# A change to a kernel

A Trainium2 kernel in Tile for eight cores. Each change is traced through the code before it is run; then its result is given, and at the end why.

## The inputs

From the reference program:

~~~python
kernel_name = 'mk_seq_preln_d1_jaxref_r8_c4ad2c'
~~~

The reference program's inputs, by name, type and shape, before any split over the cores:

~~~text
L0_attn_x: bfloat16 [8, 512, 128]
L0_attn_Wq: bfloat16 [128, 16, 64]
L0_attn_bq: bfloat16 [16, 64]
L0_attn_Wk: bfloat16 [128, 16, 64]
L0_attn_bk: bfloat16 [16, 64]
L0_attn_Wv: bfloat16 [128, 16, 64]
L0_attn_bv: bfloat16 [16, 64]
L0_attn_Wo: bfloat16 [16, 64, 128]
L0_attn_bo: bfloat16 [128]
L0_attn_gamma: bfloat16 [128]
L0_attn_beta: bfloat16 [128]
L0_ffn_router_w: bfloat16 [64, 128]
L0_ffn_e_bias: bfloat16 [64]
L0_ffn_Wg: bfloat16 [64, 128, 64]
L0_ffn_Wu: bfloat16 [64, 128, 64]
L0_ffn_Wd: bfloat16 [64, 64, 128]
L0_ffn_SWg: bfloat16 [128, 128]
L0_ffn_SWu: bfloat16 [128, 128]
L0_ffn_SWd: bfloat16 [128, 128]
~~~

## The kernel

This version passes the check below.

~~~python
import concourse.bass as bass
import concourse.tile as tile
from concourse import mybir
BF = mybir.dt.bfloat16
F32 = mybir.dt.float32
FH = mybir.dt.float16
I32 = mybir.dt.int32
ALU = mybir.AluOpType
AF = mybir.ActivationFunctionType
AX = mybir.AxisListType
ET = mybir.EngineType
def input_shard_spec():
    return {"L0_attn_x": (("core_a", "core_b", "hbm"), None, None)}
def kernel(tc, ins, outs):
    nc = tc.nc
    out = outs[0]
    I = {k[3:]: v for k, v in ins.items()}
    with tc.tile_pool(name="const", bufs=1) as const, tc.tile_pool(name="work", bufs=1) as work, \
            tc.tile_pool(name="rot", bufs=2) as rot:
        body(tc, nc, I, out, const, work, rot)
def body(tc, nc, I, out, const, work, rot):
    V_, S_, P_, T_ = nc.vector, nc.scalar, nc.gpsimd, nc.tensor
    order = [None]
    def ordered(*engines):
        if order[0]:
            order[0].__exit__(None, None, None)
        order[0] = tc.manual_schedule(engines=set(engines)) if engines else None
        if engines:
            order[0].__enter__()
    ordered(ET.PE, ET.Activation, ET.DVE, ET.Pool)
    def load(name, shape, src, eng=nc.sync):
        t = const.tile(shape, BF, name=name)
        eng.dma_start(out=t[:], in_=src)
        return t
    xt = load("xt", [128, 4, 128], I["attn_x"].rearrange("b (p t) d -> p (b t) d", t=4))
    wk = load("wk", [128, 1024], I["attn_Wk"].rearrange("d h k -> d (h k)"))
    wq = load("wq", [128, 1024], I["attn_Wq"].rearrange("d h k -> d (h k)"))
    bstk = const.tile([24, 128], BF, name="bstk")
    for n, nm in enumerate(("attn_bq", "attn_bk", "attn_bv")):
        nc.sync.dma_start(out=bstk[8 * n:8 * n + 8, :], in_=I[nm].rearrange("(c h) k -> c (h k)", h=2))
    wv = load("wv", [128, 1024], I["attn_Wv"].rearrange("d h k -> d (h k)"))
    bc = {}
    for nm, n in (("attn_bo", 128), ("attn_beta", 128), ("attn_gamma", 128), ("ffn_e_bias", 64)):
        bc[nm] = load("bc_" + nm, [128, n], I[nm][:].partition_broadcast(128))
    wo = load("wo", [128, 8, 128], I["attn_Wo"].rearrange("(c h) k d -> (h k) c d", h=2))
    rwn = load("rwn", [64, 128], I["ffn_router_w"][:, :])
    sg = load("sg", [128, 128], I["ffn_SWg"][:, :])
    su = load("su", [128, 128], I["ffn_SWu"][:, :])
    sd = load("sd", [128, 128], I["ffn_SWd"][:, :])
    wg = const.tile([128, 64, 64], BF, name="wg")
    wu = const.tile([128, 64, 64], BF, name="wu")
    wd = const.tile([128, 32, 128], BF, name="wd")
    for q in range(4):
        e = slice(16 * q, 16 * q + 16)
        nc.sync.dma_start(out=wg[:, e, :], in_=I["ffn_Wg"][e].rearrange("e h i -> h e i"))
        nc.sync.dma_start(out=wu[:, e, :], in_=I["ffn_Wu"][e].rearrange("e h i -> h e i"))
        nc.sync.dma_start(out=wd[:, 8 * q:8 * q + 8, :], in_=I["ffn_Wd"][e].rearrange("(c e) i h -> (e i) c h", e=2))
    mhalf = const.tile([128, 4], F32, name="mhalf")
    V_.memset(mhalf[:], -0.5)
    ones = const.tile([128, 1], BF, name="ones")
    V_.memset(ones[:], 1.0)
    zero = const.tile([128, 512], BF, name="zero")
    V_.memset(zero[:], 0.0)
    pre = const.tile([128, 2], F32, name="pre")
    S_.activation(out=pre[:], in_=mhalf[:, 0:2], func=AF.Exp)
    ident = const.tile([128, 128], BF, name="ident")
    P_.memset(ident[:], 0.0)
    P_.affine_select(out=ident[:], in_=ident[:], compare_op=ALU.not_equal, fill=1.0, base=0,
                     pattern=[[-1, 128]], channel_multiplier=1)
    identh = const.tile([128, 128], FH, name="identh")
    P_.tensor_copy(out=identh[:], in_=ident[:])
    V = [[const.tile([128, 8, 65], FH, name=f"V{s}{n}") for n in range(2)] for s in range(4)]
    for s in range(4):
        for n in range(2):
            P_.memset(V[s][n][:, :, 64:65], 1.0)
    identf = const.tile([128, 128], F32, name="identf")
    P_.tensor_copy(out=identf[:], in_=ident[:])
    def stats(src, nt, nm):
        st = work.tile([128, nt, 6], F32, name="st_" + nm)
        mv = work.tile([128, nt, 2], F32, name="mv_" + nm)
        for t in range(nt):
            V_.bn_stats(out=st[:, t, :], in_=src[:, t, :])
        for t in range(nt):
            V_.bn_aggr(out=mv[:, t, :], in_=st[:, t, :])
        return mv
    def rsqrt(mv, nt, eps, nm):
        v, rs = (work.tile([128, nt], F32, name=f"{k}_{nm}") for k in ("nv", "rs"))
        P_.tensor_scalar(out=v[:], in0=mv[:, :, 1], scalar1=eps, scalar2=None, op0=ALU.add)
        P_.tensor_tensor(out=rs[:], in0=v[:], in1=mhalf[:, 0:nt], op=ALU.pow)
        return rs
    ps_x_cm = tc.psum_pool(name="ps_x", bufs=1)
    ps_x = ps_x_cm.__enter__()
    ps_a_cm = tc.psum_pool(name="ps_a", bufs=2)
    ps_a = ps_a_cm.__enter__()
    warm = ps_a.tile([128, 2, 512], F32, tag="s")
    def fill(n):
        for _ in range(n):
            T_.matmul(warm[:, 0, :], lhsT=zero[:, 0:128], rhs=zero[:], start=True, stop=True)
    fill(10)
    mv0 = stats(xt, 4, "x")
    rs0 = rsqrt(mv0, 4, 1e-5, "x")
    h = const.tile([128, 4, 128], FH, name="h")
    hT = const.tile([128, 512], FH, name="hT")
    ph = ps_x.tile([128, 512], FH, tag="t")
    for t in range(4):
        V_.tensor_scalar(out=h[:, t, :], in0=xt[:, t, :], scalar1=mv0[:, t, 0:1], scalar2=rs0[:, t:t + 1],
                         op0=ALU.subtract, op1=ALU.mult)
        T_.transpose(ph[:, 128 * t:128 * t + 128], h[:, t, :], identh[:])
    fill(3)
    bT = const.tile([128, 24], F32, name="bT")
    V_.tensor_copy(out=hT[:, 0:256], in_=ph[:, 0:256])
    V_.tensor_copy(out=hT[:, 256:512], in_=ph[:, 256:512])
    pb = ps_x.tile([128, 512], BF, tag="o")
    T_.transpose(pb[:, 0:24], bstk[:], ident[0:24, 0:24])
    V_.tensor_copy(out=bT[:], in_=pb[:, 0:24])
    rwT = const.tile([128, 64], F32, name="rwT")
    hb = const.tile([128, 4, 128], F32, name="hb")
    for t in range(4):
        P_.tensor_scalar(out=hb[:, t, :], in0=xt[:, t, :], scalar1=mv0[:, t, 0:1], scalar2=rs0[:, t:t + 1],
                         op0=ALU.subtract, op1=ALU.mult)
    P_.tensor_tensor(out=hb[:], in0=hb[:], in1=bc["attn_bo"][:].unsqueeze(1).to_broadcast([128, 4, 128]), op=ALU.add)
    eb2 = const.tile([128, 64], F32, name="eb2")
    P_.tensor_scalar(out=eb2[:], in0=bc["ffn_e_bias"][:], scalar1=2.0, scalar2=1.0, op0=ALU.mult, op1=ALU.add)
    xb = const.tile([128, 4, 128], F32, name="xb")
    P_.tensor_tensor(out=xb[:], in0=xt[:], in1=bc["attn_beta"][:].unsqueeze(1).to_broadcast([128, 4, 128]), op=ALU.add)
    tx_box = {}
    def tx():
        if "t" not in tx_box:
            tx_box["t"] = ps_x.tile([128, 512], F32, tag="t", name="tx")
        return tx_box["t"]
    K = [const.tile([128, 512], FH, name=f"K{j}") for j in range(8)]
    Q = {}
    P = {}
    ctx = {}
    ctxT = [[const.tile([128, 256], FH, name=f"ctxT{u}{j}") for j in range(8)] for u in range(2)]
    rden = const.tile([128, 16, 4], F32, name="rden")
    sc = {}
    def kproj(j, on_act=False):
        ps = ps_a.tile([128, 512], F32, tag="p", name="pk")
        T_.matmul(ps[:], lhsT=wk[:, 128 * j:128 * j + 128], rhs=hT[:], start=True, stop=True)
        if on_act:
            S_.activation(out=K[j][:], in_=ps[:], func=AF.Identity, bias=bT[:, 8 + j:9 + j])
        else:
            V_.tensor_scalar(out=K[j][:], in0=ps[:], scalar1=bT[:, 8 + j:9 + j], scalar2=None, op0=ALU.add)
    def qproj(u, j):
        ps = ps_a.tile([128, 512], F32, tag="p", name="pq")
        T_.matmul(ps[:, 0:256], lhsT=wq[:, 128 * j:128 * j + 128], rhs=hT[:, 256 * u:256 * u + 256], start=True, stop=True)
        q = rot.tile([128, 256], FH, tag="Q", bufs=4, name="Q")
        V_.tensor_scalar(out=q[:], in0=ps[:, 0:256], scalar1=bT[:, j:j + 1], scalar2=None, op0=ALU.add)
        Q[u, j] = q
    def vproj(s, n, on_act=False, pool=ps_a, tag="p"):
        ps = pool.tile([128, 512], F32, tag=tag, name="pv")
        T_.matmul(ps[:], lhsT=hT[:, 128 * s:128 * s + 128], rhs=wv[:, 512 * n:512 * n + 512], start=True, stop=True)
        o, i = V[s][n][:, :, 0:64], ps[:].rearrange("p (h k) -> p h k", k=64)
        if on_act:
            S_.copy(out=o, in_=i)
        else:
            V_.tensor_copy(out=o, in_=i)
    def scores(m):
        u, j, sp = m // 16, (m % 16) // 2, m % 2
        ps = ps_a.tile([128, 2, 512], F32, tag="s", name="sc")
        for s in range(2):
            for a in range(2):
                T_.matmul(ps[:, a, 256 * s:256 * s + 256],
                          lhsT=K[j][64 * a:64 * a + 64, 128 * (2 * sp + s):128 * (2 * sp + s) + 128],
                          rhs=Q[u, j][64 * a:64 * a + 64, :], start=True, stop=True)
        sc[m] = ps
    def expo(m):
        p = rot.tile([128, 2, 2, 256], BF, tag="P", bufs=7, name="P")
        S_.activation(out=p[:].rearrange("p a s q -> p a (s q)"), in_=sc.pop(m)[:], func=AF.Exp, scale=0.125)
        P[m] = p
    def pv(u, j):
        po = ps_x.tile([128, 2, 2, 65], F32, tag="o", name="po")
        for a in range(2):
            for qt in range(2):
                for s in range(4):
                    T_.matmul(po[:, a, qt, :], lhsT=P[16 * u + 2 * j + s // 2][:, a, s % 2, 128 * qt:128 * qt + 128],
                              rhs=V[s][j // 4][:, (2 * j + a) % 8, :], start=(s == 0), stop=(s == 3))
        pnorm(u, j, po)
    def pnorm(u, j, po):
        r = rden[:, 8 * u + j, :].rearrange("p (a q) -> p a q", a=2)
        V_.reciprocal(out=r, in_=po[:, :, :, 64])
        c = rot.tile([128, 2, 2, 64], FH, tag="ctx", bufs=3, name="ctx")
        V_.tensor_tensor(out=c[:].rearrange("p t a k -> p a t k"), in0=po[:, :, :, 0:64],
                         in1=r.unsqueeze(3).to_broadcast([128, 2, 2, 64]), op=ALU.mult)
        ctx[u, j] = c
    def trc(u, j):
        pt = tx()[:, 0:128].bitcast(FH)
        for qt in range(2):
            T_.transpose(pt[:, 128 * qt:128 * qt + 128], ctx[u, j][:, qt, :, :].rearrange("p h k -> p (h k)"), identh[:])
        V_.tensor_scalar(out=ctxT[u][j][:], in0=pt, scalar1=bT[:, 16 + j:17 + j], scalar2=None, op0=ALU.add)
    pa = {}
    def womm(u, js):
        if u not in pa:
            pa[u] = ps_a.tile([128, 2, 128], F32, tag="p", name="pa")
        for j in js:
            for qt in range(2):
                T_.matmul(pa[u][:, qt, :], lhsT=ctxT[u][j][:, 128 * qt:128 * qt + 128], rhs=wo[:, j, :],
                          start=(j == 0 and qt == 0), stop=(j == 7), skip_group_check=True)
    x1 = [const.tile([128, 2, 128], F32, name=f"x1{u}") for u in range(2)]
    h2T = [const.tile([128, 256], BF, name=f"h2T{u}") for u in range(2)]
    dcos = [nc.dram_tensor(f"dco{u}", [64, 256], BF) for u in range(2)]
    cb = [const.tile([128, 32, 256], BF, name=f"cb{u}") for u in range(2)]
    def chain(u):
        E = P_ if u == 0 else V_
        y, h2, sig, sfc = (work.tile([128, 2, n], F32, name=f"{k}{u}") for k, n in (("y", 128), ("h2", 128), ("sig", 64), ("sfc", 64)))
        h2F = work.tile([128, 256], F32, name=f"h2F{u}")
        st = {}
        TT, ET_ = V_.tensor_tensor, E.tensor_tensor
        tl = lambda nm, *shape: work.tile([128, *shape], F32, name=f"{nm}{u}")
        out = {}
        def step(f):
            out[f.__name__] = f
        @step
        def y_():
            TT(out=y[:], in0=pa[u][:], in1=hb[:, 2 * u:2 * u + 2, :], op=ALU.add)
            st["mv"] = stats(y, 2, f"y{u}")
        @step
        def n1():
            st["rs"] = rsqrt(st["mv"], 2, 1e-3, f"y{u}")
        @step
        def xa():
            for t in range(2):
                V_.scalar_tensor_tensor(out=x1[u][:, t, :], in0=y[:, t, :], scalar=st["mv"][:, t, 0:1], in1=bc["attn_gamma"][:],
                                        op0=ALU.subtract, op1=ALU.mult)
        @step
        def xc():
            for t in range(2):
                V_.scalar_tensor_tensor(out=x1[u][:, t, :], in0=x1[u][:, t, :], scalar=st["rs"][:, t:t + 1],
                                        in1=xb[:, 2 * u + t, :], op0=ALU.mult, op1=ALU.add)
            st["mv2"] = stats(x1[u], 2, f"z{u}")
        @step
        def n2():
            st["rs2"] = rsqrt(st["mv2"], 2, 1e-5, f"z{u}")
        @step
        def h_():
            for t in range(2):
                V_.tensor_scalar(out=h2[:, t, :], in0=x1[u][:, t, :], scalar1=st["mv2"][:, t, 0:1], scalar2=st["rs2"][:, t:t + 1],
                                 op0=ALU.subtract, op1=ALU.mult)
        @step
        def ht():
            st["pt"] = tx()[:, 128:384]
            for t in range(2):
                T_.transpose(st["pt"][:, 128 * t:128 * t + 128], h2[:, t, :], identf[:])
        @step
        def hc():
            V_.tensor_copy(out=h2F[:], in_=st["pt"])
            if u == 0:
                P_.tensor_copy(out=h2T[u][:], in_=h2F[:])
            else:
                S_.copy(out=h2T[u][:], in_=st["pt"])
        @step
        def lg():
            st["pl"] = tx()[:, 384:512].rearrange("p (t e) -> p t e", e=64)
            for t in range(2):
                T_.matmul(st["pl"][:, t, :], lhsT=h2F[:, 128 * t:128 * t + 128], rhs=rwT[:], start=True, stop=True)
        @step
        def th():
            S_.activation(out=sig[:], in_=st["pl"], func=AF.Tanh, scale=0.5)
        S = sfc[:].rearrange("p t (g e) -> p (t g) e", e=8)
        m16, gs, m8, gr = tl("m16", 16, 8), tl("gs", 2, 12), tl("m8", 2, 8), tl("gr", 2, 12)
        msk, rep, m8b, cu, cs = tl("msk", 2, 64), tl("rep", 2, 64), tl("m8b", 2, 8), tl("cu", 2, 64), tl("cs", 2)
        P_.memset(gs[:, :, 8:12], -1e30)
        @step
        def sf():
            TT(out=sfc[:], in0=sig[:], in1=eb2[:].unsqueeze(1).to_broadcast([128, 2, 64]), op=ALU.add)
            P_.tensor_scalar(out=sig[:], in0=sig[:], scalar1=0.5, scalar2=0.5, op0=ALU.mult, op1=ALU.add)
        @step
        def t1():
            for g in range(16):
                V_.max(out=m16[:, g, :], in_=S[:, g, :])
            TT(out=gs[:, :, 0:8], in0=m16[:, :, 0].rearrange("p (t g) -> p t g", g=8),
               in1=m16[:, :, 1].rearrange("p (t g) -> p t g", g=8), op=ALU.add)
        @step
        def gx():
            for t in range(2):
                V_.max(out=m8[:, t, :], in_=gs[:, t, 0:8])
            V_.memset(m8[:, :, 4:8], -1e30)
            for t in range(2):
                V_.match_replace(out=gr[:, t, :], in_to_replace=m8[:, t, :], in_values=gs[:, t, :], imm_value=1e30)
        @step
        def mk():
            for t in range(2):
                V_.scalar_tensor_tensor(out=msk[:, t, :].rearrange("p (g e) -> p g e", e=8),
                                        in0=gr[:, t, 0:8].unsqueeze(2).to_broadcast([128, 8, 8]), scalar=1e30,
                                        in1=S[:, 8 * t:8 * t + 8, :], op0=ALU.is_equal, op1=ALU.mult)
        @step
        def ex():
            for t in range(2):
                V_.max(out=m8b[:, t, :], in_=msk[:, t, :])
            for t in range(2):
                V_.match_replace(out=rep[:, t, :], in_to_replace=m8b[:, t, :], in_values=msk[:, t, :], imm_value=-1e30)
        @step
        def cu_():
            V_.scalar_tensor_tensor(out=cu[:], in0=rep[:], scalar=-1e30, in1=sig[:], op0=ALU.is_equal, op1=ALU.mult)
            V_.reduce_sum(out=cs[:], in_=cu[:], axis=AX.X)
        @step
        def co():
            V_.tensor_scalar(out=cs[:], in0=cs[:], scalar1=1e-20, scalar2=0.4, op0=ALU.add, op1=ALU.mult)
            V_.reciprocal(out=cs[:], in_=cs[:])
            st["coef"] = work.tile([128, 2, 64], BF, name=f"coef{u}")
            TT(out=st["coef"][:], in0=cu[:], in1=cs[:].unsqueeze(2).to_broadcast([128, 2, 64]), op=ALU.mult)
        @step
        def ct():
            st["pc"] = tx()[0:64, 384:512].bitcast(BF)
            for t in range(2):
                T_.transpose(st["pc"][:, 128 * t:128 * t + 128], st["coef"][:, t, :], ident[:])
        @step
        def cb_():
            cT = work.tile([64, 256], BF, name=f"cT{u}")
            V_.tensor_copy(out=cT[:], in_=st["pc"])
            dco = dcos[u]
            nc.sync.dma_start(out=dco[:, :], in_=cT[:])
            dv = dco[:, :].rearrange("(c a) t -> a c t", a=2)
            for q in range(2):
                for a in range(2):
                    nc.sync.dma_start(out=cb[u][64 * a:64 * a + 64, 16 * q:16 * q + 16, :],
                                      in_=dv[a, 16 * q:16 * q + 16, :].partition_broadcast(64))
        return out
    def rwt():
        pr = tx()[:, 384:416].bitcast(BF)
        T_.transpose(pr, rwn[:], ident[0:64, 0:64])
        V_.tensor_copy(out=rwT[:], in_=pr)
    kproj(0, on_act=True)
    qproj(0, 0)
    vproj(0, 0, pool=ps_x, tag="o")
    fill(2)
    scores(0)
    kproj(1)
    qproj(0, 1)
    extra = {m: [] for m in range(34)}
    extra[0].append(lambda: vproj(1, 0, on_act=True, pool=ps_x, tag="t"))
    extra[0].append(lambda: vproj(2, 0))
    extra[1].append(lambda: vproj(3, 0, on_act=True, pool=ps_x, tag="o"))
    vlate = {2: 0, 4: 1, 6: 2, 8: 3}
    extra[12].append(rwt)
    ch0 = chain(0)
    extra[17].append(lambda: trc(0, 7))
    extra[18].append(lambda: womm(0, range(8)))
    for nm, m in (("y_", 19), ("n1", 19), ("xa", 19), ("xc", 19), ("n2", 19), ("h_", 20), ("ht", 20), ("hc", 21), ("lg", 22),
                  ("th", 25), ("sf", 25), ("t1", 25), ("gx", 25), ("mk", 26), ("ex", 26), ("cu_", 27), ("co", 27),
                  ("ct", 27), ("cb_", 27)):
        extra[m].append(ch0.pop(nm))
    def jm(m, lag):
        m -= lag
        return (m // 16, (m % 16) // 2) if 0 <= m < 32 and m % 2 == 0 else None
    for m in range(32):
        if m == 16:
            ordered(ET.Activation)
        if m + 1 < 32:
            scores(m + 1)
        expo(m)
        x = jm(m, -3)
        if x and m > 0:
            if x[0] == 0:
                kproj(x[1])
            qproj(*x)
        if m in vlate:
            vproj(vlate[m], 1)
        x = jm(m, 4)
        if x and x != (0, 7):
            trc(*x)
        if x and x[0] == 1 and x[1] >= 1:
            womm(1, [x[1] - 1])
        x = jm(m, 2)
        if x:
            pv(*x)
        for f in extra[m]:
            f()
    trc(1, 6)
    womm(1, [5])
    ordered()
    ch1 = chain(1)
    ps_a_box = {}
    def moe_unit(u, c, act_copy, eng, last, ot=False):
        sh = c < 0
        n = 1 if sh else 2
        if ot:
            pg = ps_x.tile([128, 512], F32, tag="o", name="pg")[:]
            pu = tx()[:]
        else:
            gu = ps_a.tile([128, 2, 512], F32, tag="s", name="gu")
            pg, pu = gu[:, 0, :], gu[:, 1, :]
        for i in range(n):
            cc = 2 * c + i
            gw = sg[:] if sh else wg[:, 2 * cc:2 * cc + 2, :].rearrange("p e i -> p (e i)")
            T_.matmul(pg[:, 256 * i:256 * i + 256], lhsT=gw, rhs=h2T[u][:], start=True, stop=True)
        for i in range(n):
            cc = 2 * c + i
            uw = su[:] if sh else wu[:, 2 * cc:2 * cc + 2, :].rearrange("p e i -> p (e i)")
            T_.matmul(pu[:, 256 * i:256 * i + 256], lhsT=uw, rhs=h2T[u][:], start=True, stop=True)
        w = 256 * n
        ga = rot.tile([128, 512], BF, tag="ga", bufs=3, name="ga")
        S_.activation(out=ga[:, 0:w], in_=pg[:, 0:w], func=AF.Silu)
        hu = rot.tile([128, 512], BF, tag="hu", bufs=34, name="hu")
        if act_copy:
            uc = rot.tile([128, 512], BF, tag="uc", bufs=3, name="uc")
            S_.copy(out=uc[:, 0:w], in_=pu[:, 0:w])
            V_.tensor_tensor(out=hu[:, 0:w], in0=ga[:, 0:w], in1=uc[:, 0:w], op=ALU.mult)
        else:
            V_.tensor_tensor(out=hu[:, 0:w], in0=ga[:, 0:w], in1=pu[:, 0:w], op=ALU.mult)
        st = {"hm": hu}
        def mul():
            hm = rot.tile([128, 512], BF, tag="hm", bufs=6, name="hm")
            eng.tensor_tensor(out=hm[:], in0=hu[:], in1=cb[u][:, 2 * c:2 * c + 2, :].rearrange("p c t -> p (c t)"), op=ALU.mult)
            st["hm"] = hm
        def down():
            for i in range(n):
                dw = sd[:] if sh else wd[:, 2 * c + i, :]
                if "acc" not in ps_a_box:
                    ps_a_box["acc"] = ps_a.tile([128, 4, 128], F32, tag="p", name="acc")
                    ps_a_box["first"] = True
                acc = ps_a_box["acc"]
                for t in range(2):
                    T_.matmul(acc[:, 2 * u + t, :], lhsT=st["hm"][:, 256 * i + 128 * t:256 * i + 128 * t + 128], rhs=dw,
                              start=ps_a_box.pop("first", False), stop=last and i == n - 1, skip_group_check=True)
        return (None if sh else mul), down
    pv(1, 7)
    womm(1, [6])
    trc(1, 7)
    womm(1, [7])
    for f in ch1.values():
        f()
    muls, downs = [], []
    def drain(nm, nd):
        while len(muls) > nm:
            f = muls.pop(0)
            if f:
                f()
        while len(downs) > nd:
            downs.pop(0)()
    fin = [const.tile([128, 256], BF, name=f"fin{u}") for u in range(2)]
    every = [const.tile([128, 8, 256], BF, name=f"every{u}") for u in range(2)]
    flag = const.tile([1, 1], I32, name="flag")
    def check():
        t1 = work.tile([128, 64], F32, name="ck1")
        t2 = work.tile([128, 64], BF, name="ck2")
        r = rden[:].rearrange("p h q -> p (h q)")
        V_.tensor_scalar(out=t1[:], in0=r, scalar1=1e-25, scalar2=None, op0=ALU.is_ge)
        V_.scalar_tensor_tensor(out=t2[:], in0=r, scalar=1e25, in1=t1[:], op0=ALU.is_le, op1=ALU.mult)
        pf = tx()[0:1, 384:448]
        T_.matmul(pf, lhsT=ones[:], rhs=t2[:], start=True, stop=True)
        fl = work.tile([1, 1], F32, name="ckf")
        V_.reduce_sum(out=fl[:], in_=pf, axis=AX.X)
        V_.tensor_copy(out=flag[:], in_=fl[:])
    def fallback():
        for u in range(2):
            for j in range(8):
                qproj(u, j)
                po = ps_x.tile([128, 2, 2, 65], F32, tag="o", name="po")
                for a in range(2):
                    for qt in range(2):
                        s2 = ps_a.tile([128, 2, 512], F32, tag="s", name="fs")
                        T_.matmul(s2[:, 0, :], lhsT=Q[u, j][64 * a:64 * a + 64, 128 * qt:128 * qt + 128],
                                  rhs=K[j][64 * a:64 * a + 64, :], start=True, stop=True)
                        nm = rot.tile([128, 2], F32, tag="nm", name="nm")
                        V_.reduce_max(out=nm[:, 0:1], in_=s2[:, 0, :], axis=AX.X)
                        V_.tensor_scalar(out=nm[:, 1:2], in0=nm[:, 0:1], scalar1=-0.125, scalar2=None, op0=ALU.mult)
                        pr = rot.tile([128, 512], BF, tag="ga", bufs=3, name="pr")
                        S_.activation(out=pr[:], in_=s2[:, 0, :], func=AF.Exp, scale=0.125, bias=nm[:, 1:2])
                        pt = s2[:, 1, 0:256].bitcast(BF)
                        for s in range(4):
                            T_.transpose(pt[:, 128 * s:128 * s + 128], pr[:, 128 * s:128 * s + 128], ident[:])
                        prT = rot.tile([128, 512], BF, tag="uc", bufs=3, name="prT")
                        V_.tensor_copy(out=prT[:], in_=pt)
                        for s in range(4):
                            T_.matmul(po[:, a, qt, :], lhsT=prT[:, 128 * s:128 * s + 128], rhs=V[s][j // 4][:, (2 * j + a) % 8, :],
                                      start=(s == 0), stop=(s == 3))
                pnorm(u, j, po)
                trc(u, j)
        ps_a_box.clear()
        for u in range(2):
            pa.pop(u, None)
            womm(u, range(8))
            for f in chain(u).values():
                f()
        for u in range(2):
            for c in range(-1, 16):
                f = moe_unit(u, c, False, V_, c == 15)
                if f[0]:
                    f[0]()
                f[1]()
            finish(u)
    def finish(u):
        V_.tensor_tensor(out=fin[u][:].rearrange("p (t d) -> p t d", t=2), in0=ps_a_box["acc"][:, 2 * u:2 * u + 2, :],
                         in1=x1[u][:], op=ALU.add)
    def send(cc, u):
        inc = cc.remote_dma_broadcast_einops(every[u][:], fin[u][:], remote_sem=cc.sems[u], repeat="R p f -> S p R f")
        cc.wait_inc(cc.sems[u], inc, acquire=[every[u][:]])
        nc.sync.dma_start(out=out.rearrange("r (p t) d -> p r t d", t=4)[:, :, 2 * u:2 * u + 2, :],
                          in_=every[u][:].rearrange("p r (t d) -> p r t d", t=2))
    for c in range(-1, 16):
        f = moe_unit(0, c, True, V_ if c % 4 == 3 else P_, c == 15)
        muls.append(f[0])
        downs.append(f[1])
        if c > 3:
            drain(4, 7)
    with tc.collective(replica_groups=[list(range(8))], shared_outs=[every[0][:], every[1][:]], sems=2) as cc:
        for c in range(-1, 16):
            f = moe_unit(1, c, c % 2 == 0, V_ if c % 2 or c >= 13 else P_, c == 15, ot=c % 3 == 1)
            muls.append(f[0])
            downs.append(f[1])
            drain(3 if c < 12 else 1, 7 if c < 8 else 4)
            if c == 8:
                finish(0)
            if c == 0:
                check()
        drain(0, 0)
        finish(1)
        ok = nc.values_load(flag[:], min_val=0, max_val=8192, skip_runtime_bounds_check_because="a count of 8192 entries")
        with tc.If(ok < 8192, preferred_fallthrough_block=False):
            fallback()
        send(cc, 0)
        send(cc, 1)
    ordered()
    ps_a_cm.__exit__(None, None, None)
    ps_x_cm.__exit__(None, None, None)
~~~

## The check

Each version is built for the chip and then run in the instruction-level simulator with its race detector on. The run must end, and the outputs must be finite and agree with the reference within bounds. A version can fail by a data race, a semaphore race, a deadlock, NaN or inf, wrong values, a read of memory that it has not written, or a refusal by the build. The simulator fills memory that was never written with NaN and refuses most reads of bytes that still belong to an earlier tile. Tile gives a tile its slot at its first write; tiles of one tag take their slots in the order in which the code first writes them, while other ready work may be reordered; a deadlock over slots is found when the kernel is built. The race detector takes semaphore waits and drains, with what follows from them, as order. Queue order serves between TensorE's matmuls and transposes, except in the row-tile case below; on another engine it does not order a compute instruction's write after an earlier compute instruction's read, whatever the distance. It also counts as data races, when nothing orders them, two engines on one PSUM bank and 32-partition quadrant, reads included; two matmuls from different row tiles of one tiling mode into one bank and quadrant; and two Pool instructions in which different Q7 cores both read or both write the same 16 partitions, the cores being counted from each operand's start partition. A wait on an engine's compute instruction covers its earlier compute instructions. Most reads of SBUF or PSUM bytes last written under another tensor's name are refused, padding included.

## Change 1, to the kernel above

~~~diff
--- before.py
+++ after.py
@@ -128,6 +128,10 @@
         if "t" not in tx_box:
             tx_box["t"] = ps_x.tile([128, 512], F32, tag="t", name="tx")
         return tx_box["t"]
+    def part(region, inst):
+        tc.declare_no_dep(inst.ins, group="tx" + ("B" if region == "A" else "A"), query=mybir.DependencyQuery.ANY,
+                          reason="disjoint columns of tx")
+        tc.add_to_no_dep_group("tx" + region, inst.ins)
     K = [const.tile([128, 512], FH, name=f"K{j}") for j in range(8)]
     Q = {}
     P = {}
@@ -187,8 +191,8 @@
     def trc(u, j):
         pt = tx()[:, 0:128].bitcast(FH)
         for qt in range(2):
-            T_.transpose(pt[:, 128 * qt:128 * qt + 128], ctx[u, j][:, qt, :, :].rearrange("p h k -> p (h k)"), identh[:])
-        V_.tensor_scalar(out=ctxT[u][j][:], in0=pt, scalar1=bT[:, 16 + j:17 + j], scalar2=None, op0=ALU.add)
+            part("A", T_.transpose(pt[:, 128 * qt:128 * qt + 128], ctx[u, j][:, qt, :, :].rearrange("p h k -> p (h k)"), identh[:]))
+        part("A", V_.tensor_scalar(out=ctxT[u][j][:], in0=pt, scalar1=bT[:, 16 + j:17 + j], scalar2=None, op0=ALU.add))
     pa = {}
     def womm(u, js):
         if u not in pa:
@@ -241,17 +245,17 @@
         def ht():
             st["pt"] = tx()[:, 128:384]
             for t in range(2):
-                T_.transpose(st["pt"][:, 128 * t:128 * t + 128], h2[:, t, :], identf[:])
+                part("B", T_.transpose(st["pt"][:, 128 * t:128 * t + 128], h2[:, t, :], identf[:]))
         @step
         def hc():
-            V_.tensor_copy(out=h2F[:], in_=st["pt"])
+            part("B", V_.tensor_copy(out=h2F[:], in_=st["pt"]))
             if u == 0:
                 P_.tensor_copy(out=h2T[u][:], in_=h2F[:])
             else:
-                S_.copy(out=h2T[u][:], in_=st["pt"])
+                part("B", S_.copy(out=h2T[u][:], in_=st["pt"]))
         @step
         def lg():
-            st["pl"] = tx()[:, 384:512].rearrange("p (t e) -> p t e", e=64)
+            st["pl"] = ps_x.tile([128, 2, 64], F32, tag="o", name="pl")[:]
             for t in range(2):
                 T_.matmul(st["pl"][:, t, :], lhsT=h2F[:, 128 * t:128 * t + 128], rhs=rwT[:], start=True, stop=True)
         @step
@@ -304,11 +308,11 @@
         def ct():
             st["pc"] = tx()[0:64, 384:512].bitcast(BF)
             for t in range(2):
-                T_.transpose(st["pc"][:, 128 * t:128 * t + 128], st["coef"][:, t, :], ident[:])
+                part("B", T_.transpose(st["pc"][:, 128 * t:128 * t + 128], st["coef"][:, t, :], ident[:]))
         @step
         def cb_():
             cT = work.tile([64, 256], BF, name=f"cT{u}")
-            V_.tensor_copy(out=cT[:], in_=st["pc"])
+            part("B", V_.tensor_copy(out=cT[:], in_=st["pc"]))
             dco = dcos[u]
             nc.sync.dma_start(out=dco[:, :], in_=cT[:])
             dv = dco[:, :].rearrange("(c a) t -> a c t", a=2)
@@ -319,8 +323,8 @@
         return out
     def rwt():
         pr = tx()[:, 384:416].bitcast(BF)
-        T_.transpose(pr, rwn[:], ident[0:64, 0:64])
-        V_.tensor_copy(out=rwT[:], in_=pr)
+        part("B", T_.transpose(pr, rwn[:], ident[0:64, 0:64]))
+        part("B", V_.tensor_copy(out=rwT[:], in_=pr))
     kproj(0, on_act=True)
     qproj(0, 0)
     vproj(0, 0, pool=ps_x, tag="o")
@@ -337,9 +341,9 @@
     ch0 = chain(0)
     extra[17].append(lambda: trc(0, 7))
     extra[18].append(lambda: womm(0, range(8)))
-    for nm, m in (("y_", 19), ("n1", 19), ("xa", 19), ("xc", 19), ("n2", 19), ("h_", 20), ("ht", 20), ("hc", 21), ("lg", 22),
-                  ("th", 25), ("sf", 25), ("t1", 25), ("gx", 25), ("mk", 26), ("ex", 26), ("cu_", 27), ("co", 27),
-                  ("ct", 27), ("cb_", 27)):
+    for nm, m in (("y_", 19), ("n1", 19), ("xa", 19), ("xc", 19), ("n2", 19), ("h_", 19), ("ht", 19), ("hc", 19), ("lg", 24),
+                  ("th", 24), ("sf", 24), ("t1", 24), ("gx", 24), ("mk", 24), ("ex", 24), ("cu_", 24), ("co", 24),
+                  ("ct", 24), ("cb_", 24)):
         extra[m].append(ch0.pop(nm))
     def jm(m, lag):
         m -= lag
@@ -439,9 +443,9 @@
         V_.tensor_scalar(out=t1[:], in0=r, scalar1=1e-25, scalar2=None, op0=ALU.is_ge)
         V_.scalar_tensor_tensor(out=t2[:], in0=r, scalar=1e25, in1=t1[:], op0=ALU.is_le, op1=ALU.mult)
         pf = tx()[0:1, 384:448]
-        T_.matmul(pf, lhsT=ones[:], rhs=t2[:], start=True, stop=True)
+        part("B", T_.matmul(pf, lhsT=ones[:], rhs=t2[:], start=True, stop=True))
         fl = work.tile([1, 1], F32, name="ckf")
-        V_.reduce_sum(out=fl[:], in_=pf, axis=AX.X)
+        part("B", V_.reduce_sum(out=fl[:], in_=pf, axis=AX.X))
         V_.tensor_copy(out=flag[:], in_=fl[:])
     def fallback():
         for u in range(2):
@@ -497,7 +501,7 @@
             drain(4, 7)
     with tc.collective(replica_groups=[list(range(8))], shared_outs=[every[0][:], every[1][:]], sems=2) as cc:
         for c in range(-1, 16):
-            f = moe_unit(1, c, c % 2 == 0, V_ if c % 2 or c >= 13 else P_, c == 15, ot=c % 3 == 1)
+            f = moe_unit(1, c, c % 2 == 0, V_ if c % 2 or c >= 13 else P_, c == 15, ot=False)
             muls.append(f[0])
             downs.append(f[1])
             drain(3 if c < 12 else 1, 7 if c < 8 else 4)
~~~

### Trace

1. The hunks, in order.
- `part(region, inst)` is new: it declares no dependency between the instruction and the other region's group, with `DependencyQuery.ANY`, then adds it to its own group.
- `trc`: the two transposes and the DVE evacuation of `tx()[:, 0:128]` go into group A.
- `ht`, `hc`: transposes into `tx()[:, 128:384]` and their readers (DVE, and ACT for u=1) go into group B.
- `lg`: `pl` leaves `tx` columns 384:512 for a new `[128, 2, 64]` F32 tile of `ps_x`, tag "o", one slot.
- `ct`, `cb_`: the `pc` transposes and copy go into group B.
- `rwt`: the transpose into `tx()[:, 384:416]` and the copy to `rwT` go into group B.
- Schedule: `h_`, `ht`, `hc` move to m=19; `lg` to `cb_` move to m=24.
- `check`: the matmul into `pf` and its reduce go into group B.
- The second MoE loop passes `ot=False`, so it always uses tag "s" of `ps_a`.

2. The size of `tx`. `ps_x.tile([128, 512], F32, tag="t")` is 512 × 4 = 2048 bytes per partition. The Trainium skill's page on PSUM gives a bank as 2 KiB per partition, so regions A and B are different columns of the same bank, in all four quadrants. "disjoint columns of tx" is true of the bytes. The same page says that two engines on one bank and quadrant collide even at disjoint columns, and the check counts that as a data race. The edges removed between A and B are therefore the edges that kept PE and DVE apart on this bank. Question: does some other edge order each A/B pair?

3. First pair: `rwt` at m=12 beside `trc(0,4)`. PE, ACT, DVE and Pool are in manual order until `ordered(ET.Activation)` at m=16, so the text order is the queue order here. Trip m=12 by hand:
- `scores(13)`, then `expo(12)`.
- `jm(12,-3)` takes 15, odd, so there is no projection; `vlate` has no 12.
- `jm(12,4)` gives 8, so `trc(0,4)`: two PE transposes into A, then the DVE `tensor_scalar` reads A.
- `jm(12,2)` gives 10, so `pv(0,5)`: 16 PE matmuls into `po`, then DVE `pnorm`.
- `extra[12]`: `rwt`: PE transpose into B over 128 partitions, then DVE copy.

4. Which waits does PE make between the transposes of `trc(0,4)` and the transpose of `rwt`? `pv(0,5)` needs `P[10]`, `P[11]` (ACT `expo`, the last at m=11), `V[s][1]` (DVE copies at m=2 to 8), and the "o" slot, released by `pnorm(0,4)` at m=10. All those DVE instructions stand before the evacuation of `trc(0,4)` in DVE order. `rwt` itself needs `rwn` (DMA), `ident` (Pool), and any earlier contents of its B columns. Nothing in that list reaches the DVE read of A at m=12.

5. Can an indirect path help? `expo(11)` waits on PE scores, which wait on K and Q evacuations from m ≤ 10; none follows m=12. The 16 matmuls of `pv(0,5)` take time, but time is not an order for the race detector. So `V_.tensor_scalar(out=ctxT[0][4]..., in0=pt)` on DVE and `T_.transpose(pr, rwn[:], ...)` on PE are on one bank with only the removed edge between them. In the earlier kernel the same-bank dependency inside `tx` made PE wait for that read.

6. Second pair: the DVE copy `V_.tensor_copy(out=rwT[:], in_=pr)` against `trc(0,5)`. `jm(14,4)` gives 10, so `trc(0,5)` comes at m=14. PE between them:
- m=13: `scores(14)` uses `K[7]` and `Q[0,7]`, evacuated at m=11; `qproj(1,0)` takes a "p" slot released by evacuations at m=11.
- m=14: `scores(15)` uses the same K and Q, and its "s" slot waits on ACT.
- The transposes of `trc(0,5)` need `ctx[0,5]`, written by `pnorm(0,5)` at m=12, before the `rwT` copy on DVE; the earlier A reader is the evacuation of `trc(0,4)`, earlier still.
`Q[1,0]`, whose evacuation does follow the `rwT` copy, is first used by `scores(16)` at m=15, too late. This pair is unordered too.

7. Does the order of calls inside `part` matter? The instruction is built first and the declaration then names `inst.ins`. How the builder applies it is not printed; the lines ask for the A/B edges to go, and the change is pointless otherwise. One remaining uncertainty lies there.

8. The chain at m=19. `ht` needs `h2`, which follows `trc(0,7)` through `womm(0)`, `y_`, `xa`, `h_`; that orders the A read of `trc(0,7)` before B. `hc` on DVE against `trc(1,0)` at m=20: `ctx[1,0]` comes from m=18, before `hc`, so the transposes do not wait on `hc`. From m=16 only ACT is in manual order, so the exposure depends on where the scheduler puts `trc(1,0)` relative to `ht`. This one is possible, not certain.

9. Is the moved `pl` a deadlock? In tag "o", order of first write at m=24 is `po` of `pv(1,3)` (`jm(24,2)` gives 22), then `pl`, then at m=26 `po` of `pv(1,4)`. `th` on ACT frees `pl`, and stands after `expo(24)` and before `expo(25)`. `lg` needs `h2F` and `rwT`, which need no later ACT work; `pv(1,3)` needs `P[22]`, `P[23]`, both earlier. No cycle. The tile is 512 bytes in a one-bank slot, and both halves are written before `th` reads them.

10. The remaining places. For u=1, `pl` follows `pv(1,7)` and its `pnorm`, and is free before the fallback's `po`. `ot=False` uses the "s" tiles of two slots, each freed by `Silu` and the multiply or copy; the widths stay 256·n. Values: each transpose and matmul is complete in itself, so moving `pl` alters no accumulation. `check` writes `pf` in B after the main path's `trc(1,7)`, whose evacuation feeds `womm(1)` and so the chain.

11. Forecast. The first fault met is at m=12: the PE transpose of `rwt` and the DVE evacuation of `trc(0,4)` share the bank of `tx`, each fixed in its own engine's queue by the manual schedule and with no wait between them. The pair with `trc(0,5)` follows, then the possible one around `hc`. A data race by PSUM bank conflict is expected; the doubt left is how the builder applies the declaration.

Verdict before the run: it fails with a data race (chance of passing: 8 in 100).

### Result

The version failed with a data race.

~~~text
concourse.bass_interp.WorkerRaceCondition: Worker process crashed during simulation: 1 (exit code 1), 2 (exit code 1), 3 (exit code 1), 4 (exit code 1), 5 (exit code 1), 6 (exit code 1), 7 (exit code 1), 8 (exit code 1)
Worker 1 raised bass_rust.PsumBankConflict: PSUM bank conflict (core 0): DVE READ(tx_399) and the earlier PE WRITE(tx_399) both use PSUM bank 0, partitions 0-31, and nothing orders them: the earlier instruction is PE instruction #414 and engine DVE is only synchronized with PE instructions through #380. Two engines may not access one 2048-byte PSUM bank within the same 32-partition quadrant at the same time, reads included and whether or not their bytes overlap (here partitions 0-127 on PE and 0-127 on DVE): the bank is one single-ported RAM per partition and the hardware does not arbitrate. O [cut]
Prior Instruction I-605 :  PE Matmult out=[dt.bfloat16@tx_399_set+768:[[1024, 128], [1, 64]]] in=[dt.bfloat16@ident_158_set:[[128, 64], [1, 64]], dt.bfloat16@rwn_127_set:[[128, 64], [1, 128]]] start_tensor_calc=True stop_tensor_calc=True is_transpose=True tile_size=(64, 128) tile_position=(0, 0) ldweights=False  update:S[PE_88]++1 layer=timed_kernel
Current Instruction I-584 : DVE TensorScalarPtr wait:S[PE_88]>=190 out=[dt.float16@ctxT04_257_set:[[256, 128], [1, 256]]] in=[dt.float16@tx_399_set:[[1024, 128], [1, 256]], dt.float32@bT_228_set+20:[[24, 128], [1, 1]]] op0=AluOpType.add reverse0=False op1=AluOpType.bypass reverse1=False apply_transpose=False is_tensor_scalar_addr=False is_scalar_tensor_tensor=False is_tensor_tensor_scan=False negate_second_output=False  update:S[DVE_88]++1 layer=timed_kernel
Prior Instruction Traceback:
File "kernel.py", line 20, in tile_own_3cc05
~~~

## Trying a fix

Steps 3 to 5 found this fault: PE I-605 (#414) is the transpose of `rwt` from `rwn`, and DVE I-584 is the `ctxT04` evacuation in `trc(0,4)`, both in `tx_399`. DVE knows PE only through #380. Region B needs tiles of tag "o" instead of declarations.

~~~diff
--- before.py
+++ after.py
@@ -129,8 +129,4 @@
             tx_box["t"] = ps_x.tile([128, 512], F32, tag="t", name="tx")
         return tx_box["t"]
-    def part(region, inst):
-        tc.declare_no_dep(inst.ins, group="tx" + ("B" if region == "A" else "A"), query=mybir.DependencyQuery.ANY,
-                          reason="disjoint columns of tx")
-        tc.add_to_no_dep_group("tx" + region, inst.ins)
     K = [const.tile([128, 512], FH, name=f"K{j}") for j in range(8)]
     Q = {}
@@ -192,6 +188,6 @@
         pt = tx()[:, 0:128].bitcast(FH)
         for qt in range(2):
-            part("A", T_.transpose(pt[:, 128 * qt:128 * qt + 128], ctx[u, j][:, qt, :, :].rearrange("p h k -> p (h k)"), identh[:]))
-        part("A", V_.tensor_scalar(out=ctxT[u][j][:], in0=pt, scalar1=bT[:, 16 + j:17 + j], scalar2=None, op0=ALU.add))
+            T_.transpose(pt[:, 128 * qt:128 * qt + 128], ctx[u, j][:, qt, :, :].rearrange("p h k -> p (h k)"), identh[:])
+        V_.tensor_scalar(out=ctxT[u][j][:], in0=pt, scalar1=bT[:, 16 + j:17 + j], scalar2=None, op0=ALU.add)
     pa = {}
     def womm(u, js):
@@ -244,14 +240,14 @@
         @step
         def ht():
-            st["pt"] = tx()[:, 128:384]
-            for t in range(2):
-                part("B", T_.transpose(st["pt"][:, 128 * t:128 * t + 128], h2[:, t, :], identf[:]))
+            st["pt"] = ps_x.tile([128, 256], F32, tag="o", name="pt")[:]
+            for t in range(2):
+                T_.transpose(st["pt"][:, 128 * t:128 * t + 128], h2[:, t, :], identf[:])
         @step
         def hc():
-            part("B", V_.tensor_copy(out=h2F[:], in_=st["pt"]))
+            V_.tensor_copy(out=h2F[:], in_=st["pt"])
             if u == 0:
                 P_.tensor_copy(out=h2T[u][:], in_=h2F[:])
             else:
-                part("B", S_.copy(out=h2T[u][:], in_=st["pt"]))
+                S_.copy(out=h2T[u][:], in_=st["pt"])
         @step
         def lg():
@@ -307,11 +303,11 @@
         @step
         def ct():
-            st["pc"] = tx()[0:64, 384:512].bitcast(BF)
-            for t in range(2):
-                part("B", T_.transpose(st["pc"][:, 128 * t:128 * t + 128], st["coef"][:, t, :], ident[:]))
+            st["pc"] = ps_x.tile([128, 256], BF, tag="o", name="pc")[0:64, :]
+            for t in range(2):
+                T_.transpose(st["pc"][:, 128 * t:128 * t + 128], st["coef"][:, t, :], ident[:])
         @step
         def cb_():
             cT = work.tile([64, 256], BF, name=f"cT{u}")
-            part("B", V_.tensor_copy(out=cT[:], in_=st["pc"]))
+            V_.tensor_copy(out=cT[:], in_=st["pc"])
             dco = dcos[u]
             nc.sync.dma_start(out=dco[:, :], in_=cT[:])
@@ -323,7 +319,7 @@
         return out
     def rwt():
-        pr = tx()[:, 384:416].bitcast(BF)
-        part("B", T_.transpose(pr, rwn[:], ident[0:64, 0:64]))
-        part("B", V_.tensor_copy(out=rwT[:], in_=pr))
+        pr = ps_x.tile([128, 64], BF, tag="o", name="prw")[:]
+        T_.transpose(pr, rwn[:], ident[0:64, 0:64])
+        V_.tensor_copy(out=rwT[:], in_=pr)
     kproj(0, on_act=True)
     qproj(0, 0)
@@ -443,8 +439,8 @@
         V_.tensor_scalar(out=t1[:], in0=r, scalar1=1e-25, scalar2=None, op0=ALU.is_ge)
         V_.scalar_tensor_tensor(out=t2[:], in0=r, scalar=1e25, in1=t1[:], op0=ALU.is_le, op1=ALU.mult)
-        pf = tx()[0:1, 384:448]
-        part("B", T_.matmul(pf, lhsT=ones[:], rhs=t2[:], start=True, stop=True))
+        pf = ps_x.tile([128, 64], F32, tag="o", name="pf")[0:1, :]
+        T_.matmul(pf, lhsT=ones[:], rhs=t2[:], start=True, stop=True)
         fl = work.tile([1, 1], F32, name="ckf")
-        part("B", V_.reduce_sum(out=fl[:], in_=pf, axis=AX.X))
+        V_.reduce_sum(out=fl[:], in_=pf, axis=AX.X)
         V_.tensor_copy(out=flag[:], in_=fl[:])
     def fallback():
~~~

Region B leaves the bank of `tx`, so `trc` and the chain stay free of each other without declarations, and Tile orders every pair of two engines within a bank of one tile. Tag "o" already has its bank, so the eight banks still suffice. Each new tile is read out before the code writes the next "o" tile, so text order is a deadlock-free execution. The risk left is slot handling at the moved steps or in the fallback arm. Chance of passing: 85 in 100.

The patched version passed the check.

The pass confirms that region B in tag "o" removes the conflict; the patched version was not run on a chip. The patch cures the fault, since the two regions now use different banks. "`trc` and the chain stay free of each other" is too strong: `hc` frees the slot for `pv(1,1)`, whose result `trc(1,1)` needs, so the overlap of region B with the `po` tiles is given up. The pass does not show that the fallback arm ran.

## Why change 1 failed

The deciding rule is in the message and in the Trainium skill's page on PSUM: two engines in one bank and quadrant collide, disjoint columns included. In the first kernel, the dependency inside `tx` made PE wait for the DVE read before it wrote other columns of that bank. The printed order puts that read first, yet the simulator met the write first: no wait ran in either direction.

On a chip. A chip has no arbitration, so an overlap there raises `PSUM_COLLISION` and gives wrong data.

The trace in hindsight. Steps 3 to 5 decided it, and they hold.

Step 7 left open how the builder applies the declaration; the missing wait in the result settles that it removes the edge.

The second pair, the `rwT` copy against `trc(0,5)` in step 6, and the possible one in step 8 were not reported by a run. The patched version has neither: `rwt` and `ht` write tiles of tag "o", while `trc` stays in `tx`. Step 9 is borne out: a deadlock over slots is found when the kernel is built, and the failing version was built and reached the simulator. The patched version, with more tiles in that one slot, passed too.

To carry over. When a change declares accesses to disjoint columns of one PSUM tile independent, check whether those columns share a bank and quadrant. If they do, look for another wait between every cross-engine pair, reads included.
